# A change to a kernel

A Trainium2 kernel in raw Bass. Each change is traced through the code before it is run; then its result is given, and at the end why.

## The inputs

The reference program's inputs, by name, type and shape:

~~~text
x: float32 [4, 512, 512]
ctx_512: float32 [4, 512, 128]
mask_SxS2_bk1: bool [512, 512]
mask_BxS2_bf0: bool [4, 512]
L0_xattn_Wq: float32 [128, 128]
L0_xattn_bq: float32 [128]
L0_xattn_Wk: float32 [128, 128]
L0_xattn_bk: float32 [128]
L0_ffn_router_w: float32 [512, 8]
L0_ffn_gate_up_w: float32 [8, 512, 512]
L0_ffn_down_w: float32 [8, 256, 512]
L0_ffn_shared_gate_w: float32 [512, 256]
L0_ffn_shared_up_w: float32 [512, 256]
L0_ffn_shared_down_w: float32 [256, 512]
~~~

## The kernel

This version passes the check below. Parts that the changes do not touch are left out, as marked.

~~~python
import numpy as np
import concourse.bass as bass
from concourse import mybir
from contextlib import ExitStack
P = 128
B, S, D, H = 4, 512, 512, 128
T = B * S
TILES = T // P
RT = S // P
# ... lines 10 to 16 stand in the diff
SCALING = float(H) ** -0.5
BIG = 3e38
MASKED = -1e30
# ... lines 20 to 27 stand in the diff
    out_t = out.rearrange("(t p) d -> t p d", p=P)
    xn_dram = nc.dram_tensor("xn_rows", (T, D), f32, kind="Internal").ap()
    xn_t = xn_dram.rearrange("(t p) d -> t p d", p=P)
    stack = ExitStack()
    with stack:
        def sb(name, shape, dt=f32):
            return stack.enter_context(nc.sbuf_tensor(name, shape, dt))
        def sem(name):
# ... lines 36 to 67 stand in the diff
        mv2 = sb("mv2", [P, SLOTS, 2])
        ve1 = sb("ve1", [P, SLOTS])
        ve2 = sb("ve2", [P, SLOTS])
        rstd1 = sb("rstd1", [P, SLOTS])
        rstd2 = sb("rstd2", [P, SLOTS])
# ... lines 73 to 87 stand in the diff
        jscatter = sb("jscatter", [P, ROUTED], i32)
        gidx = sb("gidx", [P, SLOTS, 1], i32)
        sidx = sb("sidx", [P, SLOTS, 1], i32)
        NG = ROUTED + 1
        spare = [0]
        def old(name_, shape):
            n = int(np.prod(shape[1:]))
            at, spare[0] = spare[0], spare[0] + n
            letters = "abc"[:len(shape) - 1]
# ... lines 97 to 130 stand in the diff
        hole = sb("hole", [P, ROUTED])
        jf = sb("jf", [P, ROUTED])
        bank = [stack.enter_context(nc.psum_tensor(f"bank{i}", [P, 512], f32)) for i in range(8)]
        ps_score = bank[0:2]
        ps_xnT = bank[2:4]
        ps_logit = bank[4]
# ... lines 137 to 152 stand in the diff
        wT_ps, wT_ready, ctxT_ps, ctxT_ready, proj_ps, proj_ready = (
            sem("wT_ps"), sem("wT_ready"), sem("ctxT_ps"), sem("ctxT_ready"), sem("proj_ps"), sem("proj_ready"))
        bq_ready = sem("bq_ready")
        q_ready, score_ps, xstat, bn1_s, bn2_s, ve1_s, ve2_s = (
            sem("q_ready"), sem("score_ps"), sem("xstat"), sem("bn1_s"), sem("bn2_s"), sem("ve1_s"), sem("ve2_s"))
        rstd1_s, rstd2_s, pen_s, raw_s, max_s, nbias_s, exp_s, rinv_s, x2_s, mv2_s, xn_s = (
# ... lines 159 to 167 stand in the diff
        consts_s, prob_s, G_s, R_s, OB_s = sem("consts_s"), sem("prob_s"), sem("G_s"), sem("R_s"), sem("OB_s")
        rsum_s, rsraw_s = sem("rsum_s"), sem("rsraw_s")
        gidx_s, sidx_s = sem("gidx_s"), sem("sidx_s")
        pool_step, dve_step = sem("pool_step"), sem("dve_step")
        first_table = sem("first_table")
        block = stack.enter_context(nc.Block())
        def shift(q, r, by):
            return q + (r + by) // SLOTS, (r + by) % SLOTS
        def before(engine, value):
            if not isinstance(value, int):
                value = engine.snap(engine.to_reg(value))
                engine.wait_ge(c_pool, 1)
            return value
        def num(q, r):
            return SLOTS * q + r
# ... lines 183 to 201 stand in the diff
                sp.dma_start(out_t[t], x2[:, r, :]).then_inc(st_x2[r], 16)
                if not last:
# ... lines 204 to 214 stand in the diff
                    sp.wait_ge(st_x2[r], 16 * B)
                else:
                    sp.wait_ge(y_s, n - SLOTS + 1)
                    sp.wait_ge(jxT_ps, n - SLOTS + 1)
                sp.wait_ge(st_xn[r], 16 * B)
                sp.dma_start(xg[:, r, :], xn_t[n]).then_inc(ld_xg[r], 16)
                sp.dma_start(x2[:, r, :], out_t[n]).then_inc(ld_x2[r], 16)
            def shared_store(q, r):
                n = num(q, r)
                sp.wait_ge(y_s, n + 1)
# ... lines 225 to 236 stand in the diff
            def then(ins):
                steps[0] += 1
                ins.then_inc(pool_step, 1)
# ... lines 240 to 244 left out
            g.memset(ones[:], 1.0)
            g.memset(mhalf[:], -0.5).then_inc(c_pool, 1)
# ... lines 247 to 256 stand in the diff
            pool.wait_ge(pen_ready0, 2)
            def penalty(q, r):
                if not (isinstance(q, int) and q == 0):
                    pool.wait_ge(max_s, before(pool, num(q, r) - SLOTS + 1))
                g.tensor_tensor(pen[:, r, :], mask_pen[:, r, :], kpad_pen[:, q, :], ALU.add).then_inc(pen_s, 1)
            def inv_std(q, r, stat_s, mv, ve, ve_s, rstd, rstd_s):
                t = num(q, r)
                pool.wait_ge(stat_s, before(pool, t + 1))
# ... lines 265 to 270 stand in the diff
                    inv_std(nq, nr, xstat, mv1, ve1, ve1_s, rstd1, rstd1_s)
                    penalty(nq, nr)
# ... lines 273 to 280 stand in the diff
            with pool.Fori(1, B - 1) as b:
                for r in range(RT):
# ... lines 283 to 292 left out
            iota(idx8, [[0, TILES], [-1, E]], E, 0).then_inc(first_table, 1)
            iota(k128, [[0, E], [P, TILES]], 0, 0)
            iota(a128[:], [[P, NG]], 1, 0)
            iota(tok1[:], [[0, K], [P, TILES]], 1, 1)
            iota(iota1[:], [[1, P]], 1, 0)
            iota(pidx[:], [[0, 1]], T + 1, 1)
# ... lines 299 to 306 stand in the diff
                                 ALU.mult))
            g.tensor_tensor(R[:, :, 0], R[:, :, 0],
                            tok1[:].rearrange("p k t -> p (k t)").unsqueeze(2).to_broadcast([P, K * TILES, ROUTED]),
                            ALU.mult).then_inc(R_s, 1)
            pool.wait_ge(table_s, 1)
            def gather(q, r):
                n = num(q, r)
                pool.wait_ge(jxT_ps, before(pool, n - SLOTS + 1))
                g.tensor_copy(gidx[:, r, :], jgather[:, bass.ds(n - TILES, 1)]).then_inc(gidx_s, 1)
                pool.wait_ge(gidx_s, before(pool, n - TILES + 1))
                g.indirect_dma_start(
                    out=xg[:, r, :], out_offset=None, in_=xn_dram,
                    in_offset=bass.IndirectOffsetOnAxis(ap=gidx[:, r, :], axis=0),
                    bounds_check=T - 1).then_inc(gt_xg[r], 16)
            def scatter(q, r, after_scatter=True):
                n = num(q, r)
                g.tensor_copy(sidx[:, r, :], jscatter[:, bass.ds(n - TILES, 1)]).then_inc(sidx_s, 1)
                pool.wait_ge(sidx_s, before(pool, n - TILES + 1))
                pool.wait_ge(y_s, before(pool, n + 1))
                if after_scatter:
                    pq, pr = shift(q, r, -1)
                    pool.wait_ge(add_y[pr], before(pool, 16 * (pq - J0 + 1)))
                g.indirect_dma_start(
                    out=out, out_offset=bass.IndirectOffsetOnAxis(ap=sidx[:, r, :], axis=0),
                    in_=y[:, r, :], in_offset=None, bounds_check=T + P - 1, compute_op=ALU.add).then_inc(add_y[r], 16)
            for r in range(SLOTS):
                gather(J0, r)
            for r in range(SLOTS):
                pool.wait_ge(st_y[r], 16 * J0)
# ... lines 336 to 350 left out
            for r in range(SLOTS):
                pool.wait_ge(add_y[r], 16 * (QL + (1 if r < ROUTED % SLOTS else 0)))
        @block.scalar
        def _(act):
            a = nc.scalar
            act.dma_start(mask_in[:], mask.rearrange("(r p) s -> p r s", p=P)).then_inc(ld_mask, 16)
            act.dma_start(kpad_in[:].rearrange("p b s -> p (b s)"),
                          kpad.rearrange("b s -> (b s)").partition_broadcast(P)).then_inc(ld_mask, 16)
            act.wait_ge(ld_small, 64)
            a.mul(bqk[:, 0:1], bqk[:, 0:1], SCALING).then_inc(bq_ready, 1)
            act.wait_ge(wT_ps, 1)
            a.copy(wqkT[:].rearrange("p w o -> p (w o)"), ps_proj[0][:, 0:2 * H]).then_inc(wT_ready, 1)
            act.wait_ge(bq_ready, 1)
            for b in range(B):
                act.wait_ge(ctxT_ps, b + 1)
                a.copy(ctxT[:, b % 2, :], ps_ctxT[:]).then_inc(ctxT_ready, 1)
# ... lines 367 to 370 left out
            def q_copy(q, r):
# ... lines 372 to 374 left out
                a.copy(q_tile[:, r, :], qT[:, bass.ds(P * t, P)]).then_inc(q_ready, 1)
            def expo(q, r):
                t = num(q, r)
                act.wait_ge(nbias_s, t + 1)
                a.activation(sc[:, r, :], sc[:, r, :], ACT.Exp, bias=nbias[:, r:r + 1], scale=rstd1[:, r:r + 1],
                             accum_out=rowsum[:, r:r + 1]).then_inc(exp_s, 1)
            def xnT_copy(q, r):
# ... lines 382 to 387 stand in the diff
                if not early(tq):
# ... lines 389 to 398 stand in the diff
                for d in range(RT):
                    step(*shift(b, LAG, d))
            for t in range(TILES - LAG, TILES):
                step(t // RT, t % RT, drop_q=True)
            xnT_copy(B - 1, RT - 2)
# ... lines 404 to 490 stand in the diff
                if not (isinstance(q, int) and q == 0):
                    dve.wait_ge(st_xn[r], 16 * q)
                    dve.wait_ge(xnT_ps, t - SLOTS + 1)
# ... lines 494 to 509 stand in the diff
                for d in range(RT):
# ... lines 511 to 518 stand in the diff
                steps[0] += 1
                ins.then_inc(dve_step, 1)
# ... lines 521 to 523 left out
            def choose():
                dve.wait_ge(first_table, 1)
                dve.wait_ge(lg_s, 1)
                src = lg[:]
                for k in range(K):
# ... lines 529 to 533 left out
                    if k == 0:
                        then(v.scalar_tensor_tensor(lg2, oh[:, 0], -BIG, lg[:], ALU.mult, ALU.add))
                        src = lg2
                v.tensor_scalar(top[:], top[:], -88.0, BIG, ALU.max, ALU.min).then_inc(top_s, 1)
                v.tensor_tensor(ohs[:], oh[:, 0], oh[:, 1], ALU.add).then_inc(oh_s, 1)
            def count():
# ... lines 540 to 543 left out
                v.reciprocal(prob[:], prob[:]).then_inc(prob_s, 1)
# ... lines 545 to 566 left out
            def job_of_choice():
                then(v.tensor_tensor(G, wide(slots, [P, K * TILES, NG]),
                                     a128[:].unsqueeze(1).to_broadcast([P, K * TILES, NG]), ALU.is_ge))
                v.tensor_reduce(acol[:], G[:, :, 1:NG], X, ALU.add).then_inc(G_s, 1)
                dve.wait_ge(G_s, 1)
                then(v.scalar_tensor_tensor(bcol[:], acol[:], -float(P), slots, ALU.mult, ALU.add))
            def row_of_choice(half):
                c0, c1 = half * TILES, (half + 1) * TILES
                v.tensor_tensor(OB[:, c0:c1], iota1[:].unsqueeze(1).to_broadcast([P, TILES, P]),
                                wide(bcol[:, c0:c1], [P, TILES, P]), ALU.is_equal).then_inc(OB_s, 1)
            def job_experts():
                then(v.tensor_scalar(ntile[:, 0], ntile[:, 3], float(P), 1.0, ALU.mult, ALU.add))
# ... lines 579 to 585 stand in the diff
                v.tensor_scalar(jgather[:], amap[:, 0], -1.0, 0.0, ALU.add, ALU.max)
# ... lines 587 to 605 stand in the diff
                if isinstance(q, int) and 0 < q <= J0:
                    dve.wait_ge(st_y[r], 16 * q)
                elif not isinstance(q, int) or q > J0:
                    dve.wait_ge(add_y[r], 16 * (q - J0))
                if shared:
                    dve.wait_ge(ld_x2[r], 16 * (q + 1))
# ... lines 612 to 624 stand in the diff
            count()
            job_step(0, 3, shared=True)
# ... lines 627 to 630 left out
            row_of_choice(0)
            job_step(1, 2, shared=True)
# ... lines 633 to 657 stand in the diff
            tn = nc.tensor
            pe.wait_ge(c_pool, 1)
            pe.wait_ge(ld_small, 64)
            for w in range(2):
                last = tn.transpose(ps_proj[0][:, w * H:(w + 1) * H], wqk[:, w, :], ident[:])
            last.then_inc(wT_ps, 1)
            pe.wait_ge(ld_ctx, 16)
            for b in range(B):
                if b:
                    pe.wait_ge(ctxT_ready, b)
                for r in range(RT):
                    last = tn.transpose(ps_ctxT[:, r * P:(r + 1) * P], ctx_in[:, b * RT + r, :], ident[:])
                last.then_inc(ctxT_ps, 1)
# ... lines 671 to 673 left out
                for w in range(2):
                    if b:
                        pe.wait_ge(proj_ready, 2 * b - 1 + w)
                    tn.matmul(ps_proj[w][:], wqkT[:, w, :], ctxT[:, b % 2, :], start=True, stop=True).then_inc(proj_ps, 1)
            pe.wait_ge(proj_ready, 2 * B)
            pe.wait_ge(ld_rw, 16)
            def scores(q, r):
                t = num(q, r)
                pe.wait_ge(q_ready, t + 1)
                if not (isinstance(q, int) and num(q, r) < 2):
                    pe.wait_ge(raw_s, t - 1)
                tn.matmul(ps_score[r % 2][:], q_tile[:, r, :], kT[:, bass.ds(S * q, S)], start=True,
                          stop=True).then_inc(score_ps, 1)
            def xn_transpose(q, r):
# ... lines 688 to 691 left out
                for k in range(KC):
                    last = tn.transpose(ps_xnT[r % 2][:, k * P:(k + 1) * P], xn[:, r, k * P:(k + 1) * P], ident[:])
                last.then_inc(xnT_ps, 1)
            def logits(q, r):
                t = num(q, r)
                pe.wait_ge(xnT_ready, t + 1)
                for k in range(KC):
                    last = tn.matmul(ps_logit[:, bass.ds(E * t, E)], xT[:, r % 2, k, :], rw[:, k, :],
                                     start=(k == 0), stop=(k == KC - 1))
                last.then_inc(logit_ps, 1)
            def step(q, r, last=False):
                if not last:
                    scores(*shift(q, r, 1))
                pq, pr = shift(q, r, -2)
# ... lines 706 to 719 left out
            def x_transpose(q, r):
                n = num(q, r)
                if isinstance(q, int) and q < J0:
# ... lines 723 to 760 stand in the diff
                if not early(pq):
                    h_transpose(pq, pr)
                gate_up(q, r)
                if not last:
                    x_transpose(*shift(q, r, 1))
                if not early(pq):
                    down(pq, pr)
# ... lines 768 to 774 stand in the diff
            pe.wait_ge(oh_s, 1)
            tn.matmul(ps_rank[:, 0:TILES * E], triangle[:], ohs[:].rearrange("p t e -> p (t e)"), start=True, stop=True)
# ... lines 777 to 782 left out
            for i in range(K * TILES):
                last = tn.matmul(ps_map[:, 0:2 * ROUTED], OB[:, i, :], R[:, i].rearrange("p a j -> p (a j)"),
                                 start=(i == 0), stop=(i == K * TILES - 1))
            last.then_inc(map_ps, 1)
# ... lines 787 to 794 stand in the diff
                    job_step(q, r)
            for r in range(JOBS % SLOTS):
# ... lines 797 to 800 left out
        'L0_xattn_bk', 'L0_ffn_router_w', 'L0_ffn_gate_up_w', 'L0_ffn_down_w', 'L0_ffn_shared_gate_w',
        'L0_ffn_shared_up_w', 'L0_ffn_shared_down_w']
# ... lines 803 to 809 stand in the diff
        arrays[f"in_{name}"] = a
        args.append(nc.dram_tensor(f"in_{name}", a.shape, mybir.dt.from_np(a.dtype), kind="ExternalInput").ap())
# ... lines 812 to 815 left out
~~~

## The check

Each version is built for the chip and then run in the instruction-level simulator with its race detector on. The run must end, and the outputs must be finite and agree with the reference within bounds. A version can fail by a data race, a semaphore race, a deadlock, NaN or inf, wrong values, a read of memory that it has not written, or a refusal by the build. The simulator fills memory that was never written with NaN and refuses most reads of bytes that still belong to an earlier tile.

## Change 1, to the kernel above

~~~diff
--- before.py
+++ after.py
@@ -10,7 +10,9 @@
 KC = D // P
 E, K, I = 8, 2, 256
 IC = I // P
-SHARED = E
+SHARED = 0
+LATE = E // 2 + 2
+CH = 2
 ROUTED = (K * T + E * (P - 1)) // P
 JOBS = TILES + ROUTED
 EPS = 1e-5
@@ -20,8 +22,10 @@
 LAG = 2
 HEAD = RT + LAG
 LOOP_END = B - 1
+SCRATCH = 2048
 SLOTS = 4
 def build(nc, x, ctx, mask, kpad, wq, bq, wk, bk, router_w, gate_up_w, down_w, sg_w, su_w, sd_w, out):
+    f32r = mybir.dt.float32r
     f32, bf16, i32, u8 = mybir.dt.float32, mybir.dt.bfloat16, mybir.dt.int32, mybir.dt.uint8
     ALU, ACT, X = mybir.AluOpType, mybir.ActivationFunctionType, mybir.AxisListType.X
     x_t = x.rearrange("b (r p) d -> (b r) p d", p=P)
@@ -36,32 +40,53 @@
             return stack.enter_context(nc.semaphore(name))
         def sems(name, n=SLOTS):
             return [sem(f"{name}{i}") for i in range(n)]
-        gu = sb("gu", [P, E + 1, KC, 2 * I])
-        dn = sb("dn", [P, E + 1, IC, D])
+        LN = E + 1 - LATE
+        under = ExitStack()
+        def u(name, shape, dt=f32):
+            return under.enter_context(nc.sbuf_tensor(name, shape, dt))
+        u("gu_hi_head", [P, LATE, KC, 2 * I])
+        qkT = u("qkT", [P, 2 * T])
+        ctx_in = u("ctx_in", [P, TILES, H])
+        u("dn_hi_head", [P, LATE, IC, D])
+        ctxT = u("ctxT", [P, 2, S])
+        mask_in = u("mask_in", [P, RT, S], u8)
+        kpad_in = u("kpad_in", [P, B, S], u8)
+        q_tile = u("q_tile", [P, SLOTS, P])
+        u("dn_hi_rest", [P, LN * IC * D - 2 * S - (RT + B) * S // 4 - SLOTS * P])
+        u("gu_lo_head", [P, LATE, KC, 2 * I], bf16)
+        pens = u("pens", [P, RT + B + SLOTS, S], bf16)
+        u("dn_lo_head", [P, LATE, IC, D], bf16)
+        wqk = u("wqk", [P, 2, H])
+        wqkT = u("wqkT", [P, 2, H])
+        oh = u("oh", [P, K, TILES, E])
+        ohs = u("ohs", [P, TILES, E])
+        triangle = u("triangle", [P, P])
+        iota1 = u("iota1", [P, P])
+        u("dn_lo_rest", [P, LN * IC * D - 8 * H - 2 * K * TILES * E - 2 * TILES * E - 4 * P], bf16)
+        xT = u("xT", [P, 2, KC, P])
+        xn = u("xn", [P, SLOTS, D])
+        under.close()
+        gu_hi = sb("gu_hi", [P, E + 1, KC, 2 * I], f32r)
+        dn_hi = sb("dn_hi", [P, E + 1, IC, D], f32r)
+        gu_lo = sb("gu_lo", [P, E + 1, KC, 2 * I], bf16)
+        dn_lo = sb("dn_lo", [P, E + 1, IC, D], bf16)
+        x_hi = sb("x_hi", [P, 2, KC, P], f32r)
+        x_lo = sb("x_lo", [P, 2, KC, P], f32r)
+        h_lo = sb("h_lo", [P, 2, IC, P], f32r)
+        x_bf = sb("x_bf", [P, 2, KC, P], bf16)
+        mask_pen = pens[:, 0:RT]
+        kpad_pen = pens[:, RT:RT + B]
+        pen = pens[:, RT + B:]
+        qT = qkT[:, 0:T]
+        kT = qkT[:, T:2 * T]
+        stage = sb("stage", [P, 3, CH, D])
         rw = sb("rw", [P, KC, E])
-        wqk = sb("wqk", [P, 2, H])
-        wqkT = sb("wqkT", [P, 2, H])
         bqk = sb("bqk", [P, 2])
         ident = sb("ident", [P, P])
         ones = sb("ones", [P, P])
-        triangle = sb("triangle", [P, P])
-        ctx_all = sb("ctx_all", [P, TILES * H + 2 * S])
-        ctx_in = ctx_all[:, 0:TILES * H].rearrange("p (t h) -> p t h", h=H)
-        ctxT = ctx_all[:, TILES * H:].rearrange("p (a s) -> p a s", a=2)
-        qkT = sb("qkT", [P, 2 * T])
-        qT = qkT[:, 0:T]
-        kT = qkT[:, T:2 * T]
-        q_tile = sb("q_tile", [P, SLOTS, P])
-        mask_in = sb("mask_in", [P, RT, S], u8)
-        kpad_in = sb("kpad_in", [P, B, S], u8)
-        pens = sb("pens", [P, RT + B + SLOTS, S], bf16)
-        mask_pen = pens[:, 0:RT]
-        kpad_pen = pens[:, RT:RT + B]
-        pen = pens[:, RT + B:]
         xin = sb("xin", [P, SLOTS, D])
         sc = sb("sc", [P, SLOTS, S])
         x2 = sb("x2", [P, SLOTS, D])
-        xn = sb("xn", [P, SLOTS, D])
         bn1 = sb("bn1", [P, SLOTS, 6])
         mv1 = sb("mv1", [P, SLOTS, 2])
         bn2 = sb("bn2", [P, SLOTS, 6])
@@ -73,15 +98,13 @@
         rowmax = sb("rowmax", [P, SLOTS])
         nbias = sb("nbias", [P, SLOTS])
         rowsum = sb("rowsum", [P, SLOTS])
-        rsraw = sb("rsraw", [P, SLOTS])
         rinv = sb("rinv", [P, SLOTS])
         mhalf = sb("mhalf", [P, 1])
         xg = sc
-        xT = sb("xT", [P, 2, KC, P])
-        sg = sb("sg", [P, 2, I])
+        y = xin
         h = sb("h", [P, 2, I])
-        hT = sb("hT", [P, 2, IC, P])
-        y = xin
+        h_hi = sb("h_hi", [P, 2, IC, P], f32r)
+        h_bf = sb("h_bf", [P, 2, IC, P], bf16)
         jprob = sb("jprob", [P, JOBS])
         jexpert = sb("jexpert", [P, JOBS], i32)
         jgather = sb("jgather", [P, ROUTED], i32)
@@ -97,34 +120,32 @@
             return pens[:].rearrange("p r s -> p (r s)").bitcast(f32)[:, at:at + n].rearrange(
                 f"p ({' '.join(letters)}) -> p {' '.join(letters)}", **dict(zip(letters[1:], shape[2:])))
         G = old("G", [P, K * TILES, NG])
-        lg = sb("lg", [P, TILES, E])
         eq = old("eq", [P, TILES, E])
         key = old("key", [P, TILES, E])
         lg2 = old("lg2", [P, TILES, E])
-        oh = sb("oh", [P, K, TILES, E])
-        ohs = sb("ohs", [P, TILES, E])
+        idx8 = old("idx8", [P, TILES, E])
+        rank = old("rank", [P, 2, TILES, E])
+        cum = old("cum", [P, 2, TILES, E])
+        k128 = old("k128", [P, E, TILES])
+        cmp = old("cmp", [P, E, TILES])
+        place = old("place", [P, TILES, E])
+        ecmp = old("ecmp", [P, ROUTED, E])
+        lg = sb("lg", [P, TILES, E])
         top = sb("top", [P, K, TILES])
         best = sb("best", [P, TILES])
         prob = sb("prob", [P, K, TILES])
         pexp = sb("pexp", [P, K, TILES])
-        idx8 = old("idx8", [P, TILES, E])
-        rank = old("rank", [P, 2, TILES, E])
-        cum = old("cum", [P, 2, TILES, E])
         cnt = sb("cnt", [P, E])
-        k128 = old("k128", [P, E, TILES])
-        cmp = old("cmp", [P, E, TILES])
         ntile = sb("ntile", [P, 4, E])
-        place = old("place", [P, TILES, E])
         slot1 = sb("slot1", [P, K, TILES])
         base = sb("base", [P, E])
         a128 = sb("a128", [P, NG])
-        R = ctx_all[:, 0:K * TILES * 2 * ROUTED].rearrange("p (c m a) -> p c m a", m=2, a=ROUTED)
         acol = sb("acol", [P, K * TILES])
         bcol = sb("bcol", [P, K * TILES])
         tok1 = sb("tok1", [P, K, TILES])
-        iota1 = sb("iota1", [P, P])
         OB = qkT[:].rearrange("p (c j) -> p c j", j=P)
-        ecmp = sb("ecmp", [P, ROUTED, E])
+        R = stage[:].rearrange("p s c d -> p (s c d)")[:, 0:K * TILES * 2 * ROUTED].rearrange(
+            "p (c m a) -> p c m a", m=2, a=ROUTED)
         efl = sb("efl", [P, ROUTED])
         amap = sb("amap", [P, 2, ROUTED])
         pidx = sb("pidx", [P, 1])
@@ -137,16 +158,18 @@
         ps_ctxT = bank[7]
         ps_proj = bank[5:7]
         ps_g = bank[0:2]
-        ps_xT = bank[2]
+        ps_xT = [bank[2], bank[7]]
         ps_hT = bank[3]
         ps_y = bank[5:7]
         ps_rank = bank[4]
-        ps_map = bank[7]
-        ld_ctx, ld_small, ld_mask, ld_rw, ld_ws, ld_w = sem("ld_ctx"), sem("ld_small"), sem("ld_mask"), sem("ld_rw"), sem("ld_ws"), sem("ld_w")
+        ps_map = bank[4]
+        ld_ctx, ld_small, ld_mask, ld_rw = sem("ld_ctx"), sem("ld_small"), sem("ld_mask"), sem("ld_rw")
         ld_x, st_x2, st_xn = sems("ld_x"), sems("st_x2"), sems("st_xn")
         ld_xg, ld_x2, st_y = sems("ld_xg"), sems("ld_x2"), sems("st_y")
         gt_xg, add_y = sems("gt_xg"), sems("add_y")
         st_trash = sem("st_trash")
+        ld_st = sems("ld_st", 3)
+        hi_s, lo_s = sem("hi_s"), sem("lo_s")
         c_pool = sem("c_pool")
         c_zero = sem("c_zero")
         pen_ready0 = sem("pen_ready0")
@@ -159,9 +182,9 @@
             sem("rstd1_s"), sem("rstd2_s"), sem("pen_s"), sem("raw_s"), sem("max_s"), sem("nbias_s"), sem("exp_s"),
             sem("rinv_s"), sem("x2_s"), sem("mv2_s"), sem("xn_s"))
         xnT_ps, xnT_ready, logit_ps = sem("xnT_ps"), sem("xnT_ready"), sem("logit_ps")
-        jxT_ps, jxT_s, g_ps, silu_s, h_s, hT_ps, hT_s, y_ps, y_s = (
-            sem("jxT_ps"), sem("jxT_s"), sem("g_ps"), sem("silu_s"), sem("h_s"), sem("hT_ps"), sem("hT_s"),
-            sem("y_ps"), sem("y_s"))
+        jxT_ps, xhi_s, xbf_s, xlo_s, g_ps, silu_s, h_s, hT_ps, hhi_s, hbf_s, hlo_s, y_ps, y_s = (
+            sem("jxT_ps"), sem("xhi_s"), sem("xbf_s"), sem("xlo_s"), sem("g_ps"), sem("silu_s"), sem("h_s"),
+            sem("hT_ps"), sem("hhi_s"), sem("hbf_s"), sem("hlo_s"), sem("y_ps"), sem("y_s"))
         lg_s, top_s, pexp_s, oh_s, rank_ps, rank_s, map_ps, map_s, table_s = (
             sem("lg_s"), sem("top_s"), sem("pexp_s"), sem("oh_s"), sem("rank_ps"), sem("rank_s"),
             sem("map_ps"), sem("map_s"), sem("table_s"))
@@ -183,19 +206,35 @@
         J0 = TILES // SLOTS
         def early(q):
             return isinstance(q, int) and q < 0
+        def third(pair, place, i):
+            return pair[0][:, place, CH * i:CH * (i + 1), :] if i < 2 else pair[1][:, place]
+        gu_src = gate_up_w.rearrange("e (k p) f -> e p k f", p=P)
+        dn_src = down_w.rearrange("e (k p) d -> e p k d", p=P)
+        def chunk_number(expert, i):
+            return 3 * (expert + 1) + i
         @block.sync
         def _(sp):
             sp.dma_start(wqk[:, 0, :], wq).then_inc(ld_small, 16)
             sp.dma_start(wqk[:, 1, :], wk).then_inc(ld_small, 16)
             sp.dma_start(bqk[:, 0:1], bq.rearrange("(p o) -> p o", o=1)).then_inc(ld_small, 16)
             sp.dma_start(bqk[:, 1:2], bk.rearrange("(p o) -> p o", o=1)).then_inc(ld_small, 16)
-            sp.dma_start(ctx_in, ctx.rearrange("b (r p) h -> p (b r) h", p=P)).then_inc(ld_ctx, 16)
+            sp.dma_start(ctx_in[:], ctx.rearrange("b (r p) h -> p (b r) h", p=P)).then_inc(ld_ctx, 16)
             for r in range(SLOTS):
                 sp.dma_start(xin[:, r, :], x_t[r]).then_inc(ld_x[r], 16)
             sp.dma_start(rw[:], router_w.rearrange("(k p) e -> p k e", p=P)).then_inc(ld_rw, 16)
-            sp.dma_start(gu[:, SHARED, :, 0:I], sg_w.rearrange("(k p) f -> p k f", p=P)).then_inc(ld_ws, 16)
-            sp.dma_start(gu[:, SHARED, :, I:2 * I], su_w.rearrange("(k p) f -> p k f", p=P)).then_inc(ld_ws, 16)
-            sp.dma_start(dn[:, SHARED], sd_w.rearrange("(k p) d -> p k d", p=P)).then_inc(ld_ws, 16)
+            for i in range(2):
+                for half, w in enumerate((sg_w, su_w)):
+                    sp.dma_start(stage[:, i, :, half * I:(half + 1) * I],
+                                 w.rearrange("(k p) f -> p k f", p=P)[:, CH * i:CH * (i + 1), :]).then_inc(ld_st[i], 16)
+            sp.dma_start(stage[:, 2, 0, :], sd_w.rearrange("(k p) d -> p k d", p=P)[:, 0, :]).then_inc(ld_st[2], 16)
+            sp.dma_start(stage[:, 2, 1, :], sd_w.rearrange("(k p) d -> p k d", p=P)[:, 1, :]).then_inc(ld_st[2], 16)
+            def weights(expert, i):
+                c = chunk_number(expert, i)
+                sp.wait_ge(hi_s, c - 2)
+                sp.wait_ge(lo_s, c - 2)
+                src = gu_src[expert, :, CH * i:CH * (i + 1), :] if i < 2 else dn_src[expert]
+                for a in range(CH):
+                    sp.dma_start(stage[:, i, a, :], src[:, a, :]).then_inc(ld_st[i], 16)
             def attention_io(q, r, last=False):
                 t = num(q, r)
                 sp.wait_ge(x2_s, t + 1)
@@ -204,11 +243,17 @@
                     sp.dma_start(xin[:, r, :], x_t[t + SLOTS]).then_inc(ld_x[r], 16)
                 sp.wait_ge(xn_s, t + 1)
                 sp.dma_start(xn_t[t], xn[:, r, :]).then_inc(st_xn[r], 16)
+            for i in range(3):
+                weights(0, i)
             with sp.Fori(0, B - 1) as b:
                 for r in range(RT):
                     attention_io(b, r)
+                    if r < 3:
+                        weights(b + 1, r)
             for r in range(RT):
                 attention_io(B - 1, r, last=True)
+                if r < 3:
+                    weights(B, r)
             def shared_load(q, r):
                 n = num(q, r)
                 if isinstance(q, int) and q == 0:
@@ -225,12 +270,19 @@
                 sp.dma_start(out_t[n], y[:, r, :]).then_inc(st_y[r], 16)
             for r in range(SLOTS):
                 shared_load(0, r)
-            with sp.Fori(0, TILES // SLOTS - 1) as q:
+            for q in range(J0 - 1):
                 for r in range(SLOTS):
                     shared_store(q, r)
                     shared_load(q + 1, r)
-            for r in range(SLOTS):
-                shared_store(TILES // SLOTS - 1, r)
+                    if q == J0 - 2 and r in (1, 3):
+                        sp.wait_ge(map_ps, 1)
+                        for i in range(3):
+                            weights(B + (r + 1) // 2, i)
+            shared_store(J0 - 1, 0)
+            for i in range(3):
+                weights(E - 1, i)
+            for r in range(1, SLOTS):
+                shared_store(J0 - 1, r)
         @block.gpsimd
         def _(pool):
             steps = [0]
@@ -247,10 +299,6 @@
             zeros = xT[:].rearrange("p s k t -> p (s k t)")[:, 0:D]
             then(g.memset(zeros, 0.0))
             g.dma_start(out_t[TILES], zeros).then_inc(st_trash, 16)
-            for e in range(E):
-                act_w = gate_up_w[e].rearrange("(k p) f -> p k f", p=P)
-                g.dma_start(gu[:, e], act_w).then_inc(ld_w, 16)
-                g.dma_start(dn[:, e], down_w[e].rearrange("(k p) d -> p k d", p=P)).then_inc(ld_w, 16)
             pool.wait_ge(ld_mask, 32)
             g.tensor_scalar(mask_pen, mask_in[:], MASKED, None, ALU.mult).then_inc(pen_ready0, 1)
             g.tensor_scalar(kpad_pen, kpad_in[:], MASKED, None, ALU.mult).then_inc(pen_ready0, 1)
@@ -265,6 +313,10 @@
                 g.tensor_scalar(ve[:, r:r + 1], mv[:, r, 1:2], EPS, None, ALU.add).then_inc(ve_s, 1)
                 pool.wait_ge(ve_s, before(pool, t + 1))
                 g.tensor_tensor(rstd[:, r:r + 1], ve[:, r:r + 1], mhalf[:], ALU.pow).then_inc(rstd_s, 1)
+            def low_part(place, i, c):
+                pool.wait_ge(hi_s, before(pool, c + 1))
+                g.tensor_tensor(third((gu_lo, dn_lo), place, i), stage[:, i],
+                                third((gu_hi, dn_hi), place, i).bitcast(f32), ALU.subtract).then_inc(lo_s, 1)
             def step(q, r, first=False, last=False):
                 if not last:
                     nq, nr = shift(q, r, 1)
@@ -273,8 +325,12 @@
                 if not first:
                     pq, pr = shift(q, r, -1)
                     inv_std(pq, pr, mv2_s, mv2, ve2, ve2_s, rstd2, rstd2_s)
+                if r < 3:
+                    low_part(q + 1, r, chunk_number(q, r))
             inv_std(0, 0, xstat, mv1, ve1, ve1_s, rstd1, rstd1_s)
             penalty(0, 0)
+            for i in range(3):
+                low_part(SHARED, i, i)
             step(0, 0, first=True)
             for r in range(1, RT):
                 step(0, r)
@@ -299,8 +355,11 @@
             then(g.memset(triangle[:], 1.0))
             g.affine_select(out=triangle[:], in_=triangle[:], compare_op=ALU.is_gt, fill=0.0, base=0,
                             pattern=[[1, P]], channel_multiplier=-1).then_inc(consts_s, 1)
+            for i in range(3):
+                low_part(B + 1, i, chunk_number(B, i))
             pool.wait_ge(G_s, 1)
             pool.wait_ge(prob_s, 1)
+            pool.wait_ge(lo_s, chunk_number(B, 2) + 1)
             then(g.tensor_tensor(R[:, :, 0], G[:, :, 0:ROUTED], G[:, :, 1:NG], ALU.subtract))
             then(g.tensor_tensor(R[:, :, 1], R[:, :, 0],
                                  prob[:].rearrange("p k t -> p (k t)").unsqueeze(2).to_broadcast([P, K * TILES, ROUTED]),
@@ -382,6 +441,9 @@
                 t = num(q, r)
                 act.wait_ge(xnT_ps, t + 1)
                 a.copy(xT[:, r % 2].rearrange("p k t -> p (k t)"), ps_xnT[r % 2][:]).then_inc(xnT_ready, 1)
+            def high_part(place, i, c, visit):
+                act.wait_ge(ld_st[i], 32 * (visit + 1))
+                a.copy(third((gu_hi, dn_hi), place, i), stage[:, i]).then_inc(hi_s, 1)
             def step(q, r, drop_q=False):
                 expo(q, r)
                 tq, tr = shift(q, r, -2)
@@ -389,10 +451,14 @@
                     xnT_copy(tq, tr)
                 if not drop_q:
                     q_copy(*shift(q, r, 2))
+                if r < 3:
+                    high_part(q + 1, r, chunk_number(q, r), q + 1)
             act.wait_ge(proj_ready, 2 * B)
             act.wait_ge(st_trash, 16)
             q_copy(0, 0)
             q_copy(0, 1)
+            for i in range(3):
+                high_part(SHARED, i, i, 0)
             for t in range(HEAD):
                 step(t // RT, t % RT)
             with act.Fori(1, LOOP_END) as b:
@@ -404,87 +470,110 @@
             xnT_copy(B - 1, RT - 1)
             act.wait_ge(logit_ps, TILES)
             a.copy(lg[:].rearrange("p t e -> p (t e)"), ps_logit[:, 0:TILES * E]).then_inc(lg_s, 1)
-            def jxT_copy(q, r):
+            def x_high(q, r):
                 n = num(q, r)
                 act.wait_ge(jxT_ps, n + 1)
-                a.copy(xT[:, r % 2].rearrange("p k t -> p (k t)"), ps_xT[:]).then_inc(jxT_s, 1)
+                if not (isinstance(q, int) and n < 2):
+                    act.wait_ge(g_ps, n - 1)
+                bank_ = ps_xT[r % 2][:].rearrange("p (k t) -> p k t", k=KC)
+                a.copy(x_hi[:, r % 2], bank_).then_inc(xhi_s, 1)
+                a.copy(x_bf[:, r % 2], bank_).then_inc(xbf_s, 1)
+            def h_high(q, r):
+                n = num(q, r)
+                act.wait_ge(hT_ps, n + 1)
+                if not (isinstance(q, int) and n < 2):
+                    act.wait_ge(y_ps, n - 1)
+                bank_ = ps_hT[:, 0:I].rearrange("p (c t) -> p c t", c=IC)
+                a.copy(h_hi[:, r % 2], bank_).then_inc(hhi_s, 1)
+                a.copy(h_bf[:, r % 2], bank_).then_inc(hbf_s, 1)
             def silu(q, r):
                 n = num(q, r)
                 act.wait_ge(g_ps, n + 1)
-                a.activation(sg[:, r % 2, :], ps_g[r % 2][:, 0:I], ACT.Silu,
+                if not (isinstance(q, int) and n < 2):
+                    act.wait_ge(hT_ps, n - 1)
+                a.activation(h[:, r % 2, :], ps_g[r % 2][:, 0:I], ACT.Silu,
                              scale=jprob[:, bass.ds(n, 1)]).then_inc(silu_s, 1)
             def job_step(q, r, last=False):
+                pq, pr = shift(q, r, -1)
+                if not early(pq):
+                    h_high(pq, pr)
                 silu(q, r)
                 if not last:
-                    jxT_copy(*shift(q, r, 1))
+                    x_high(*shift(q, r, 1))
             act.wait_ge(first_table, 1)
-            jxT_copy(0, 0)
+            for r in range(SLOTS):
+                act.wait_ge(st_xn[r], 16 * B)
+            act.wait_ge(logit_ps, TILES)
+            x_high(0, 0)
             act.wait_ge(top_s, 1)
             a.activation(pexp[:], top[:], ACT.Exp, scale=-1.0).then_inc(pexp_s, 1)
-            job_step(0, 0)
-            job_step(0, 1)
+            for n in range(2):
+                job_step(0, n)
+                high_part(B + 1, n, chunk_number(B, n), B + 1)
+            high_part(B + 1, 2, chunk_number(B, 2), B + 1)
             act.wait_ge(rank_ps, 1)
             a.copy(rank.rearrange("p a t e -> p (a t e)"), ps_rank[:, 0:2 * TILES * E]).then_inc(rank_s, 1)
-            job_step(0, 2)
-            job_step(0, 3)
-            for r in range(SLOTS):
-                job_step(1, r)
-            job_step(2, 0)
-            job_step(2, 1)
+            for n in range(2, 10):
+                job_step(n // SLOTS, n % SLOTS)
             act.wait_ge(map_ps, 1)
             a.copy(amap[:].rearrange("p a j -> p (a j)"), ps_map[:, 0:2 * ROUTED]).then_inc(map_s, 1)
-            job_step(2, 2)
-            job_step(2, 3)
-            for r in range(SLOTS):
-                job_step(3, r)
-            act.wait_ge(table_s, 1)
+            for n in range(10, TILES):
+                if n == TILES - 1:
+                    act.wait_ge(table_s, 1)
+                job_step(n // SLOTS, n % SLOTS)
+                for c in range(2 * (n - 10), min(2 * (n - 10) + 2, 3 * LN)):
+                    e, i = B + 1 + c // 3, c % 3
+                    high_part(e + 1, i, chunk_number(e, i), e + 1)
             QF = JOBS // SLOTS
-            with act.Fori(TILES // SLOTS, QF) as q:
+            with act.Fori(J0, QF) as q:
                 for r in range(SLOTS):
                     job_step(q, r)
             for r in range(JOBS % SLOTS):
                 job_step(QF, r, last=(r == JOBS % SLOTS - 1))
+            h_high(QF, JOBS % SLOTS - 1)
         @block.vector
         def _(dve):
             v = nc.vector
-            def stats(q, r, src, arrived, arrived_at, bn, bn_s, mv, mv_s):
-                t = num(q, r)
-                dve.wait_ge(arrived, arrived_at)
-                v.bn_stats(bn[:, r, :], src[:, r, :]).then_inc(bn_s, 1)
-                dve.wait_ge(bn_s, before(dve, t + 1))
+            def x_stats(q, r):
+                dve.wait_ge(ld_x[r], 16 * (q + 1))
+                v.bn_stats(bn1[:, r, :], xin[:, r, :]).then_inc(bn1_s, 1)
+            def x2_stats(q, r):
+                dve.wait_ge(x2_s, num(q, r) + 1)
+                v.bn_stats(bn2[:, r, :], x2[:, r, :]).then_inc(bn2_s, 1)
+            def aggregate(q, r, bn, bn_s, mv, mv_s):
+                dve.wait_ge(bn_s, before(dve, num(q, r) + 1))
                 v.bn_aggr(mv[:, r, :], bn[:, r, :]).then_inc(mv_s, 1)
-            def x_stats(q, r):
-                stats(q, r, xin, ld_x[r], 16 * (q + 1), bn1, bn1_s, mv1, xstat)
-            def scores(q, r):
+            def raw_scores(q, r):
                 t = num(q, r)
                 dve.wait_ge(score_ps, t + 1)
                 dve.wait_ge(xstat, t + 1)
                 v.scalar_tensor_tensor(sc[:, r, :], xin[:, r, :], mv1[:, r, 0:1], ps_score[r % 2][:],
                                        ALU.subtract, ALU.mult).then_inc(raw_s, 1)
+            def mask_and_max(q, r):
+                t = num(q, r)
                 dve.wait_ge(raw_s, before(dve, t + 1))
                 dve.wait_ge(pen_s, before(dve, t + 1))
                 v.tensor_tensor_reduce(out=sc[:, r, :], in0=sc[:, r, :], in1=pen[:, r, :], scale=1.0, scalar=-BIG,
                                        op0=ALU.add, op1=ALU.max, accum_out=rowmax[:, r:r + 1]).then_inc(max_s, 1)
+            def neg_max(q, r):
+                t = num(q, r)
                 dve.wait_ge(max_s, t + 1)
                 dve.wait_ge(rstd1_s, t + 1)
                 v.scalar_tensor_tensor(nbias[:, r:r + 1], rowmax[:, r:r + 1], -1.0, rstd1[:, r:r + 1],
                                        ALU.mult, ALU.mult).then_inc(nbias_s, 1)
-            def residual(q, r):
-                t = num(q, r)
-                dve.wait_ge(exp_s, t + 1)
+            def kept_sum(q, r):
+                dve.wait_ge(exp_s, num(q, r) + 1)
                 v.scalar_tensor_tensor(rowsum[:, r:r + 1], rowmax[:, r:r + 1], MASKED / 2, rowsum[:, r:r + 1],
                                        ALU.is_gt, ALU.mult).then_inc(rsum_s, 1)
-                dve.wait_ge(rsum_s, t + 1)
-                v.reciprocal(rsraw[:, r:r + 1], rowsum[:, r:r + 1]).then_inc(rsraw_s, 1)
-                dve.wait_ge(rsraw_s, t + 1)
-                v.scalar_tensor_tensor(rinv[:, r:r + 1], rowmax[:, r:r + 1], MASKED / 2, rsraw[:, r:r + 1],
-                                       ALU.is_gt, ALU.mult).then_inc(rinv_s, 1)
-                dve.wait_ge(rinv_s, t + 1)
+            def inv_sum(q, r):
+                dve.wait_ge(rsum_s, num(q, r) + 1)
+                v.reciprocal(rinv[:, r:r + 1], rowsum[:, r:r + 1]).then_inc(rinv_s, 1)
+            def residual(q, r):
+                dve.wait_ge(rinv_s, num(q, r) + 1)
                 if not (isinstance(q, int) and q == 0):
                     dve.wait_ge(st_x2[r], 16 * q)
                 v.scalar_tensor_tensor(x2[:, r, :], sc[:, r, :], rinv[:, r:r + 1], xin[:, r, :],
                                        ALU.mult, ALU.add).then_inc(x2_s, 1)
-                stats(q, r, x2, x2_s, t + 1, bn2, bn2_s, mv2, mv2_s)
             def normal(q, r):
                 t = num(q, r)
                 dve.wait_ge(rstd2_s, t + 1)
@@ -494,16 +583,29 @@
                 v.tensor_scalar(xn[:, r, :], x2[:, r, :], mv2[:, r, 0:1], rstd2[:, r:r + 1],
                                 ALU.subtract, ALU.mult).then_inc(xn_s, 1)
             def step(q, r, last=False):
+                one, two = shift(q, r, -1), shift(q, r, -2)
+                lag1, lag2 = not early(one[0]), not early(two[0])
+                raw_scores(q, r)
+                if lag1:
+                    kept_sum(*one)
+                mask_and_max(q, r)
+                if lag1:
+                    inv_sum(*one)
+                neg_max(q, r)
+                if lag1:
+                    residual(*one)
                 if not last:
                     x_stats(*shift(q, r, 1))
-                scores(q, r)
-                pq, pr = shift(q, r, -1)
-                if not early(pq):
-                    residual(pq, pr)
-                pq, pr = shift(q, r, -2)
-                if not early(pq):
-                    normal(pq, pr)
+                if lag1:
+                    x2_stats(*one)
+                if not last:
+                    aggregate(*shift(q, r, 1), bn1, bn1_s, mv1, xstat)
+                if lag2:
+                    normal(*two)
+                if lag1:
+                    aggregate(*one, bn2, bn2_s, mv2, mv2_s)
             x_stats(0, 0)
+            aggregate(0, 0, bn1, bn1_s, mv1, xstat)
             for t in range(HEAD):
                 step(t // RT, t % RT)
             with dve.Fori(1, LOOP_END) as b:
@@ -511,8 +613,12 @@
                     step(*shift(b, LAG, d))
             for t in range(TILES - LAG, TILES):
                 step(t // RT, t % RT, last=(t == TILES - 1))
+            kept_sum(B - 1, RT - 1)
+            inv_sum(B - 1, RT - 1)
             residual(B - 1, RT - 1)
             normal(B - 1, RT - 2)
+            x2_stats(B - 1, RT - 1)
+            aggregate(B - 1, RT - 1, bn2, bn2_s, mv2, mv2_s)
             normal(B - 1, RT - 1)
             steps = [0]
             def then(ins):
@@ -579,7 +685,7 @@
                 then(v.tensor_tensor(ecmp[:], wide(a128[:, 0:ROUTED], [P, ROUTED, E]),
                                      ntile[:, 0].unsqueeze(1).to_broadcast([P, ROUTED, E]), ALU.is_ge))
                 then(v.tensor_reduce(efl[:], ecmp[:], X, ALU.add))
-                v.tensor_scalar(jexpert[:, TILES:JOBS], efl[:], float(E - 1), None, ALU.min)
+                v.tensor_scalar(jexpert[:, TILES:JOBS], efl[:], float(E - 1), 1.0, ALU.min, ALU.add)
             def tables():
                 dve.wait_ge(map_s, 1)
                 then(v.tensor_scalar(hole[:], amap[:, 0], 0.0, None, ALU.is_equal))
@@ -587,19 +693,31 @@
                 then(v.scalar_tensor_tensor(jf[:], hole[:], pidx[:], amap[:, 0], ALU.mult, ALU.add))
                 v.tensor_copy(jprob[:, TILES:JOBS], amap[:, 1])
                 v.tensor_scalar(jscatter[:], jf[:], -1.0, None, ALU.add).then_inc(table_s, 1)
-            def hT_copy(q, r):
-                n = num(q, r)
-                dve.wait_ge(hT_ps, n + 1)
-                if n is not None and not (isinstance(q, int) and num(q, r) < 2):
+            def h_low(q, r):
+                n = num(q, r)
+                dve.wait_ge(hbf_s, n + 1)
+                if not (isinstance(q, int) and n < 2):
                     dve.wait_ge(y_ps, n - 1)
-                v.tensor_copy(hT[:, r % 2].rearrange("p c t -> p (c t)"), ps_hT[:, 0:I]).then_inc(hT_s, 1)
+                v.tensor_tensor(h_lo[:, r % 2], ps_hT[:, 0:I].rearrange("p (c t) -> p c t", c=IC),
+                                h_hi[:, r % 2].bitcast(f32), ALU.subtract).then_inc(hlo_s, 1)
+            def x_low(q, r):
+                n = num(q, r)
+                dve.wait_ge(xbf_s, n + 1)
+                if not (isinstance(q, int) and n < 2):
+                    dve.wait_ge(g_ps, n - 1)
+                v.tensor_tensor(x_lo[:, r % 2], ps_xT[r % 2][:].rearrange("p (k t) -> p k t", k=KC),
+                                x_hi[:, r % 2].bitcast(f32), ALU.subtract).then_inc(xlo_s, 1)
+            def low_part(expert, i):
+                dve.wait_ge(hi_s, chunk_number(expert, i) + 1)
+                v.tensor_tensor(third((gu_lo, dn_lo), expert + 1, i), stage[:, i],
+                                third((gu_hi, dn_hi), expert + 1, i).bitcast(f32), ALU.subtract).then_inc(lo_s, 1)
             def gated(q, r):
                 n = num(q, r)
+                if isinstance(q, int) and n == TILES:
+                    dve.wait_ge(table_s, 1)
                 dve.wait_ge(silu_s, n + 1)
-                if not (isinstance(q, int) and num(q, r) < 2):
-                    dve.wait_ge(hT_ps, n - 1)
                 v.scalar_tensor_tensor(h[:, r % 2, :], ps_g[r % 2][:, I:2 * I], jprob[:, bass.ds(n, 1)],
-                                       sg[:, r % 2, :], ALU.mult, ALU.mult).then_inc(h_s, 1)
+                                       h[:, r % 2, :], ALU.mult, ALU.mult).then_inc(h_s, 1)
             def y_out(q, r, shared):
                 n = num(q, r)
                 dve.wait_ge(y_ps, n + 1)
@@ -612,13 +730,18 @@
                     v.tensor_tensor(y[:, r, :], ps_y[r % 2][:], x2[:, r, :], ALU.add).then_inc(y_s, 1)
                 else:
                     v.tensor_copy(y[:, r, :], ps_y[r % 2][:]).then_inc(y_s, 1)
-            def job_step(q, r, shared=False):
+            def job_step(q, r, shared=False, last=False):
                 pq, pr = shift(q, r, -1)
                 if not early(pq):
-                    hT_copy(pq, pr)
+                    h_low(pq, pr)
                 gated(q, r)
+                if not last:
+                    x_low(*shift(q, r, 1))
                 if not early(pq):
                     y_out(pq, pr, shared)
+            for r in range(SLOTS):
+                dve.wait_ge(st_xn[r], 16 * B)
+            x_low(0, 0)
             choose()
             for r in range(3):
                 job_step(0, r, shared=True)
@@ -633,25 +756,24 @@
             row_of_choice(1)
             job_step(1, 3, shared=True)
             job_experts()
-            job_step(2, 0, shared=True)
-            job_step(2, 1, shared=True)
-            job_step(2, 2, shared=True)
+            for n in range(8, 11):
+                job_step(n // SLOTS, n % SLOTS, shared=True)
             tables()
-            job_step(2, 3, shared=True)
-            for r in range(SLOTS):
-                job_step(3, r, shared=True)
+            for n in range(11, TILES + 1):
+                c0 = 2 * (n - 11)
+                for c in range(c0, min(c0 + 2, 3 * LN)):
+                    low_part(B + 1 + c // 3, c % 3)
+                job_step(n // SLOTS, n % SLOTS, shared=True)
             QF = JOBS // SLOTS
-            dve.wait_ge(table_s, 1)
-            job_step(TILES // SLOTS, 0, shared=True)
             for r in range(1, SLOTS):
-                job_step(TILES // SLOTS, r)
-            with dve.Fori(TILES // SLOTS + 1, QF) as q:
+                job_step(J0, r)
+            with dve.Fori(J0 + 1, QF) as q:
                 for r in range(SLOTS):
                     job_step(q, r)
             for r in range(JOBS % SLOTS):
-                job_step(QF, r)
+                job_step(QF, r, last=(r == JOBS % SLOTS - 1))
             lq, lr = QF, JOBS % SLOTS - 1
-            hT_copy(lq, lr)
+            h_low(lq, lr)
             y_out(lq, lr, False)
         @block.tensor
         def _(pe):
@@ -723,38 +845,53 @@
                     pe.wait_ge(ld_xg[r], 16 * (q + 1))
                 else:
                     pe.wait_ge(gt_xg[r], 16 * (q - J0 + 1))
-                if not (isinstance(q, int) and num(q, r) == 0):
-                    pe.wait_ge(jxT_s, n)
+                if not (isinstance(q, int) and num(q, r) < 2):
+                    pe.wait_ge(xlo_s, n - 1)
                 for k in range(KC):
-                    last = tn.transpose(ps_xT[:, k * P:(k + 1) * P], xg[:, r, k * P:(k + 1) * P], ident[:])
+                    last = tn.transpose(ps_xT[r % 2][:, k * P:(k + 1) * P], xg[:, r, k * P:(k + 1) * P], ident[:])
                 last.then_inc(jxT_ps, 1)
             def expert(n):
                 return pe.value_load(jexpert[0:1, bass.ds(n, 1)], min_val=0, max_val=E)
             def gate_up(q, r):
                 n = num(q, r)
                 e = expert(n)
-                pe.wait_ge(jxT_s, n + 1)
+                pe.wait_ge(xhi_s, n + 1)
                 if not (isinstance(q, int) and num(q, r) < 2):
                     pe.wait_ge(h_s, n - 1)
                 for k in range(KC):
-                    last = tn.matmul(ps_g[r % 2][:], xT[:, r % 2, k, :], gu[:, e, k, :], start=(k == 0), stop=(k == KC - 1))
+                    tn.matmul(ps_g[r % 2][:], x_hi[:, r % 2, k, :], gu_hi[:, e, k, :], start=(k == 0), stop=False)
+                pe.wait_ge(xbf_s, n + 1)
+                for k in range(KC):
+                    tn.matmul(ps_g[r % 2][:], x_bf[:, r % 2, k, :], gu_lo[:, e, k, :], start=False, stop=False)
+                pe.wait_ge(xlo_s, n + 1)
+                for k in range(KC):
+                    last = tn.matmul(ps_g[r % 2][:], x_lo[:, r % 2, k, :], gu_hi[:, e, k, :], start=False,
+                                     stop=(k == KC - 1))
                 last.then_inc(g_ps, 1)
             def h_transpose(q, r):
                 n = num(q, r)
                 pe.wait_ge(h_s, n + 1)
                 if not (isinstance(q, int) and num(q, r) == 0):
-                    pe.wait_ge(hT_s, n)
+                    pe.wait_ge(hlo_s, n)
+                    pe.wait_ge(hbf_s, n)
                 for c in range(IC):
                     last = tn.transpose(ps_hT[:, c * P:(c + 1) * P], h[:, r % 2, c * P:(c + 1) * P], ident[:])
                 last.then_inc(hT_ps, 1)
             def down(q, r):
                 n = num(q, r)
                 e = expert(n)
-                pe.wait_ge(hT_s, n + 1)
+                pe.wait_ge(hhi_s, n + 1)
                 if not (isinstance(q, int) and num(q, r) < 2):
                     pe.wait_ge(y_s, n - 1)
                 for c in range(IC):
-                    last = tn.matmul(ps_y[r % 2][:], hT[:, r % 2, c, :], dn[:, e, c, :], start=(c == 0), stop=(c == IC - 1))
+                    tn.matmul(ps_y[r % 2][:], h_hi[:, r % 2, c, :], dn_hi[:, e, c, :], start=(c == 0), stop=False)
+                pe.wait_ge(hbf_s, n + 1)
+                for c in range(IC):
+                    tn.matmul(ps_y[r % 2][:], h_bf[:, r % 2, c, :], dn_lo[:, e, c, :], start=False, stop=False)
+                pe.wait_ge(hlo_s, n + 1)
+                for c in range(IC):
+                    last = tn.matmul(ps_y[r % 2][:], h_lo[:, r % 2, c, :], dn_hi[:, e, c, :], start=False,
+                                     stop=(c == IC - 1))
                 last.then_inc(y_ps, 1)
             def job_step(q, r, last=False):
                 pq, pr = shift(q, r, -1)
@@ -768,7 +905,7 @@
             pe.wait_ge(first_table, 1)
             pe.wait_ge(raw_s, TILES)
             x_transpose(0, 0)
-            pe.wait_ge(ld_ws, 16 * 3)
+            pe.wait_ge(lo_s, 3)
             job_step(0, 0)
             job_step(0, 1)
             pe.wait_ge(consts_s, 1)
@@ -787,8 +924,8 @@
             for n in range(10, TILES):
                 if n == TILES - 1:
                     pe.wait_ge(table_s, 1)
-                    pe.wait_ge(ld_w, 16 * 2 * E)
                 job_step(n // SLOTS, n % SLOTS)
+            pe.wait_ge(lo_s, 3 * (E + 1))
             QF = JOBS // SLOTS
             with pe.Fori(TILES // SLOTS, QF) as q:
                 for r in range(SLOTS):
@@ -803,7 +940,7 @@
 def kernel(**inputs):
     import concourse.bacc as _bacc
     from concourse.bass_utils import run_bass_kernel_spmd as _run
-    nc = _bacc.Bacc("TRN2", target_bir_lowering=False, num_devices=1)
+    nc = _bacc.Bacc("TRN2", target_bir_lowering=False, num_devices=1, dynamic_dma_scratch_size=SCRATCH)
     arrays, args = {}, []
     for name in _INS:
         a = np.ascontiguousarray(inputs[name])
~~~

### Trace

1. Diff in order:
   - Constants: `SHARED = 0`, `LATE = 6`, `CH = 2`, `SCRATCH = 2048`.
   - SBUF: stack `under` is closed, then `gu_hi`, `dn_hi`, `gu_lo`, `dn_lo`, `x_hi`, `x_lo`, `h_lo`, `x_bf` are laid over it. `stage` is new, `R` moves into `stage`, and `ecmp` joins the `old` tables.
   - PSUM: `ps_xT` becomes banks 2 and 7, and `ps_map` becomes bank 4.
   - Semaphores: `ld_st`, `hi_s`, `lo_s`, `xhi_s`, `xbf_s`, `xlo_s`, `hhi_s`, `hbf_s`, `hlo_s`.
   - Sync: weights come in chunks through `stage`, and the shared loop is unrolled.
   - Pool: the weight DMAs go, and `low_part` and a `lo_s` wait before R arrive.
   - ACT: `high_part`, `x_high`, `h_high`, and silu into `h`.
   - DVE: attention is reordered; `h_low`, `x_low`, `low_part`, and expert + 1 in `jexpert`.
   - PE: three matmul groups per product and `lo_s` waits. The scratch size is passed to the builder.

2. Does the overlay line up? Bytes per partition:
   - `gu_hi` is 9·4·512·4 = 73728; under it 49152 + 16384 + 8192 = 73728.
   - `dn_hi` is 36864; under it 24576 + 4096 + 2048 + 2048 + 2048 + 2048.
   - `gu_lo` is 36864 = 24576 + 12288 (`pens`).
   - `dn_lo` is 18432 = 12288 + 4608 + 1536.
   - `x_hi` lies on `xT` (4096). `x_lo`, `h_lo` and `x_bf` (4096 + 2048 + 2048) lie on `xn`.
   
   Live attention data therefore lies only under places 6 to 8 and the x/h buffers.

3. Space. The overlay is 178176 and `stage` 12288, giving 190464. `rw`, `bqk`, `ident`, `ones` add 1160. `xin`, `sc`, `x2` add 24576, reaching 216200. Statistics add about 390, `h`, `h_hi`, `h_bf` 5120, job tables with ROUTED = 39 and JOBS = 55 add 784, routing tables about 2608. The sum is about 225100 against 229376 − 2048 = 227328. Padding of some 40 small tensors to 32 bytes adds about 1 KiB at most, so it fits. The `old` tables end at 1280 + 384 + 128 + 256 + 256 + 3·128 + 312 = 3000 of 3072 floats. R takes 2496 of 3072.

4. Do x/h writes hit live `xn` or `xT`? ACT has `act.wait_ge(st_xn[r], 16 * B)` and `act.wait_ge(logit_ps, TILES)` before `x_high(0, 0)`. DVE waits for `st_xn` and then for `xbf_s`. Both the store readers and the PE readers are finished, so this closes.

5. PSUM sharing. For bank 2 or 7, ACT reads twice, DVE starts after `xbf_s` n+1, and PE rewrites after `xlo_s` n−1. In bank 3, DVE follows `hbf_s` and PE waits for `hlo_s` and `hbf_s` n. In `ps_g`, `gated` follows `silu_s` and PE follows `h_s`. Bank 4 for the map: OB depends on slots, which depend on ACT's rank copy, so the map follows that read. No collision appears. Each of the gate/up and down matmuls pairs f32r with f32r or bf16 with bf16.

6. Chunks in attention. `chunk_number(e, i) = 3(e+1)+i`; `weights` waits for `hi_s` and `lo_s` at c−2, which means chunk c−3 of the same slot is consumed. ACT waits for 32·(visit+1), two DMAs per visit, the full total. At step (1,0): chunk 6, place 2, `ld_st[0]` 96, correct. Pool's low part at t waits for ACT step t, whose `xnT_copy(t-2)` needs Pool step t−1 only, so there is no cycle. The last step (3,2) handles chunk 14; chunks 15 to 17 go to place 5 after jobs 0 and 1.

7. Does R overwrite a staged chunk? Pool waits for `lo_s` 18 first, and sync issues expert 5 only after `map_ps` 1. R is thus written after chunk 17 is consumed and read before chunk 18 lands. The same chain orders Pool's increments of `lo_s` before those of DVE. It also frees OB, G, triangle and iota1 before places 6 to 8 are written.

8. Late chunks, ACT side. After `job_step(n)` for n = 10..14, local chunks are (0,1), (2,3), (4,5), (6,7), (8). With `B + 1 + c // 3`, local 0 to 2 are expert 5, 3 to 5 expert 6, and 6 to 8 expert 7.

9. Late chunks, DVE side. In `for n in range(11, TILES + 1)` the low parts come before `job_step(n)`: n=11 takes 0,1; n=12 takes 2,3; n=13 takes 4,5; n=14 takes 6,7; n=15 takes 8. DVE's `job_step(n)` runs `y_out` of n−1, so `y_s` reaches n in it.

10. When does sync issue each expert?
   - Expert 5 comes at q=2, r=1, after store 9, which waits for `y_s` 10. That is given by DVE job 10, before any late low part. This one closes.
   - Expert 6 comes at q=2, r=3. Ahead of it stands `shared_store(2, 3)` with n = 11 and `sp.wait_ge(y_s, n + 1)`, that is `y_s` 12.
   - Expert 7 follows store 12 (`y_s` 13, DVE job 13), and DVE first needs it at n=14, so this distance is enough.

11. Is `y_s` 12 reachable before expert 6 is loaded? `y_out(11)` sits in DVE `job_step(12)`. At n=12 DVE first runs local chunk 2 and then local chunk 3, which is `low_part(6, 0)` with `dve.wait_ge(hi_s, 22)`. ACT makes increment 22 in `high_part(7, 0, 21, 7)`, which waits for `ld_st[0]` at 256. The DMAs of visit 7 are `weights(6, 0)`, behind store 11. After DVE job 11, `y_s` is 11.

12. The cycle is: sync waits for `y_s` 12; DVE stands at `hi_s` 22 ahead of job 12; ACT stands at `ld_st[0]` 256; those DMAs come after sync's wait. No other line increments `ld_st[0]`, `hi_s` or `y_s` for these values. Only seven visits (224) have been issued.

13. Forecast: nothing found before this point fails. The riskiest overlays are closed by `map_ps` and `st_xn`. The cycle of step 12 is met on every schedule in the shared jobs, around job 12, so the run should stop there in a deadlock.

Verdict before the run: it deadlocks (chance of passing: 4 in 100).

### Result

The version deadlocked.

~~~text
DeadlockException: Deadlock detected!
simulate(): machine quiescent with 8 timeline(s) still parked — deadlock:
  Core 0: ACT waits for SP, SP waits for DVE, DVE waits for ACT.
  The program has branches, so an instruction said to be still to come may never run.
  Core 0: ACT is stuck at I-1430 (TensorCopy, kernel.py:446): ld_st0 (Sem137) is 224 and must be >= 256. SP I-345 (DMACopy, kernel.py:237) would add 16, but comes 5 instructions after I-336, where SP is stuck; 3 more instructions would add to it.
  Core 0: SP is stuck at I-336 (DMACopy, kernel.py:270): y_s (Sem185) is 11 and must be >= 12. DVE I-2285 (TensorTensor, kernel.py:730) would add 1, but comes 7 instructions after I-2273, where DVE is stuck; 15 more instructions would add to it.
  Core 0: DVE is stuck at I-2273 (TensorTensor, kernel.py:712): hi_s (Sem140) is 21 and must be >= 22. ACT I-1430 (TensorCopy, kernel.py:446) would add 1, but ACT is stuck at it; 5 more instructions would add to it.
  Core 0: PE is stuck at I-4260 (EventSemaphore, just before kernel.py:887): hhi_s (Sem181) is 11 and must be >= 12. ACT I-1433 (TensorCopy, kernel.py:487) would add 1, but comes 2 instructions after I-1430, where ACT is stuck; 11 more instructions would add to it.
  Core 0: PL is stuck at I-730 (TensorCopy, kernel.py:374): jxT_ps (Sem173) is 14 and must be >= 15. PE I-4364 (Matmult, kernel.py:851) would add 1, but comes 42 instructions after I-4260, where PE is stuck; 8 more instructions would add to it.
~~~

## Trying a fix

Step 12 of the trace found it: `ld_st0` 224 of 256 (ACT), `y_s` 11 of 12 (SP) and `hi_s` 21 of 22 (DVE). `r in (1, 3)` sets it off. Expert 6 must be issued behind store 10, whose `y_s` 11 comes from DVE job 11.

~~~diff
--- before.py
+++ after.py
@@ -275,8 +275,8 @@
                     shared_store(q, r)
                     shared_load(q + 1, r)
-                    if q == J0 - 2 and r in (1, 3):
+                    if q == J0 - 2 and r in (1, 2):
                         sp.wait_ge(map_ps, 1)
                         for i in range(3):
-                            weights(B + (r + 1) // 2, i)
+                            weights(B + r, i)
             shared_store(J0 - 1, 0)
             for i in range(3):
~~~

Expert 6 now follows `y_s` 11. Chunks 21 and 22 need `lo_s` 19 and 20, given at n=11; chunk 23 needs 21, given by DVE's first low part at n=12. Store 11 and load 15 follow, early enough for PE job 14. Expert 7 keeps its distance. The visit counts and space stay unchanged. What remains is a fault in the routed jobs that the deadlock hid, such as the smaller scratch or the numerical bounds. Chance of passing: 82 in 100.

The patched version passed the check.

The pass confirms that the patched order ends with values within bounds, in the simulator only; the patched version was not run on a chip. It cures the fault: expert 6's loads no longer stand behind store 11, whose `y_s` 12 DVE gives only after `low_part(6, 0)` has consumed the first of them. Nothing of the change is given up, but store 11 and load 15 now follow expert 6's waits. "Must be issued behind store 10" is too strong: with ACT's and DVE's order as it is, the cycle only forbids `weights(6, 0)` to wait for store 11 or a later one.

## Why change 1 failed

The rule that decides the case comes from the code: an engine does not pass an unmet wait, so a load may not be queued behind a store whose awaited count another engine reaches only after it has consumed that load. Job 11 does not use expert 6's weights; DVE's program order puts `low_part(6, 0)` ahead of `y_out` of job 11. Before the change Pool issued all routed weights up front, with no wait on `y_s`, and PE waited for `ld_w` before the routed jobs. A chip would hang too (not run); the Trainium skill's "Debugging Trainium Hangs" names unsatisfiable semaphore waits as a cause.

The trace in hindsight. The forecast was right: step 11 decided it and step 12 closed the cycle. Step 5's claim that OB depends on slots and the rank copy rests partly on left-out lines, and step 3's padding figure is a guess. The failing run settled that the version builds and gets past expert 5's staging. It did not reach expert 7's loads of step 10 or the overlay under places 7 and 8; the patched version, which leaves both as they were, ran through them and passed.

To carry over. When weight loads are queued behind result stores on one engine, compare the store count awaited before each load with the count the consuming engine has produced when it first needs that load, including the one-job lag of `y_out`.
